# A change to a kernel

A Trainium2 kernel in raw Bass for eight cores. Each change is traced through the code before it is run; then its result is given, and at the end why.

## The inputs

From the reference program:

~~~python
kernel_name = 'mk_prb_d1_jaxref_1024_1c2c69'
def setup_inputs(seed: int = 0):
    np.random.seed(seed)
    _w = jnp.asarray
    def _L0_attn_setup():
        import jax, jax.numpy as jnp
        import numpy as np
        N_HEAD = 16
        key = jax.random.key(seed)
        k1, k2, k3, k4 = jax.random.split(key, 4)
        B, T, C = (2, 2048, 1024)
        x = jax.random.normal(k1, (B, T, C), dtype=jnp.float32)
        W_attn = jax.random.normal(k2, (C, 2 * C), dtype=jnp.float32) * 0.02
        b_attn = jax.random.normal(k3, (2 * C,), dtype=jnp.float32) * 0.02
        head_weights = jax.random.normal(k4, (N_HEAD, C), dtype=jnp.float32) * (1.0 / np.sqrt(C))
        return {'x': x, 'W_attn': W_attn, 'b_attn': b_attn, 'head_weights': head_weights}
    _L0_attn_in = _L0_attn_setup()
    def _L0_ffn_setup():
        import jax, jax.numpy as jnp
        import numpy as np
        B, S, H, E, F = (2, 2048, 1024, 8, 4096)
        key = jax.random.key(seed)
        k1, k2, k3, k4 = jax.random.split(key, 4)
        h = jax.random.normal(k1, (B, S, H), dtype=jnp.float32)
        Wr = jax.random.normal(k2, (H, E), dtype=jnp.float32) / np.sqrt(H)
        W1 = jax.random.normal(k3, (E, H, F), dtype=jnp.float32) / np.sqrt(H)
        W2 = jax.random.normal(k4, (E, F, H), dtype=jnp.float32) / np.sqrt(F)
        return {'h': h, 'Wr': Wr, 'W1': W1, 'W2': W2}
    _L0_ffn_in = _L0_ffn_setup()
    _d = {
        "L0_attn_x": _L0_attn_in["x"],
        "L0_attn_W_attn": _L0_attn_in["W_attn"],
        "L0_attn_b_attn": _L0_attn_in["b_attn"],
        "L0_attn_head_weights": _L0_attn_in["head_weights"],
        "L0_ffn_Wr": _L0_ffn_in["Wr"],
        "L0_ffn_W1": _L0_ffn_in["W1"],
        "L0_ffn_W2": _L0_ffn_in["W2"],
    }
    _x0 = _d["L0_attn_x"]
    _d["L0_attn_x"] = jax.random.normal(jax.random.fold_in(jax.random.key(seed), 1), (4, 4096, 1024), dtype=_x0.dtype)
    del _x0
    return _d
~~~

## The kernel

This version passes the check below. Parts that the changes do not touch are left out, as marked.

~~~python
import contextlib
import numpy as np
import concourse.bass as bass
import concourse.mybir as mybir
from concourse.bass_utils import run_bass_kernel_spmd
F32 = mybir.dt.float32
BF16 = mybir.dt.bfloat16
I32 = mybir.dt.int32
AF = mybir.ActivationFunctionType
ALU = mybir.AluOpType
AX = mybir.AxisListType
P = 128
C = 1024
CG = 8
T_CORE = 2048
NSLOT = 16
HEADS = 16
HS = 64
E = 8
NEG = -1e9
BT = 256
NB = 4096 // BT + 7
NFC = 4
WROWS = E * NFC * P
NSTAGED = 256
BIG = 1.0e6
class Steps:
    def __init__(self, eng, sem):
        self.eng, self.sem, self.n = eng, sem, 0
    def mark(self, ins):
        ins.then_inc(self.sem, 1)
        self.n += 1
    def settle(self):
        self.eng.wait_ge(self.sem, self.n)
CHUNK = 12
def key_chunks(nst):
    out, at = [], 0
    left = -(-nst // CHUNK)
    while left:
        n = nst - at if left == 1 else -(-(nst - at) // (4 * left)) * 4
        out.append((at, n))
        at += n
        left -= 1
    return out
class Unit:
    def __init__(self, j, g0, G, first_of_slot, last_of_slot):
        self.j, self.g0, self.G = j, g0, G
        self.first_of_slot, self.last_of_slot = first_of_slot, last_of_slot
        self.nst = 2 * (j + 1)
        self.chunks = key_chunks(self.nst)
        self.nc = len(self.chunks)
        if self.nc == 1:
            m = max(1, CHUNK // self.nst)
            self.steps = [(i, min(m, G - i), 0) for i in range(0, G, m)]
        else:
            self.steps = [(i, 1, c) for i in range(G) for c in range(self.nc)]
    def col(self, i, c):
        return i * self.nc + c
def attention_units():
    out = []
    for j in range(NSLOT):
        G = 8 if j < 2 else 4 if j < 4 else 2 if j < 8 else 1
        for g0 in range(0, 8, G):
            out.append(Unit(j, g0, G, g0 == 0, g0 + G == 8))
    return out
def build_program():
    nc = bass.Bass("TRN2", target_bir_lowering=False)
    x_seq = nc.dram_tensor("x_seq", [4096, C], F32, kind="ExternalInput").ap()
    w_attn = nc.dram_tensor("w_attn", [C, 2 * C], F32, kind="ExternalInput").ap()
    b_attn = nc.dram_tensor("b_attn", [2 * C], F32, kind="ExternalInput").ap()
    head_w = nc.dram_tensor("head_w", [HEADS, C], F32, kind="ExternalInput").ap()
    wr_in = nc.dram_tensor("wr_in", [C, E], F32, kind="ExternalInput").ap()
    w1_in = nc.dram_tensor("w1_in", [E, C, 4096], F32, kind="ExternalInput").ap()
    w2_in = nc.dram_tensor("w2_in", [E, 4096, C], F32, kind="ExternalInput").ap()
    tri01 = nc.dram_tensor("tri01", [P, P], BF16, kind="ExternalInput").ap()
    iota01 = nc.dram_tensor("iota01", [P, P], BF16, kind="ExternalInput").ap()
    padv = nc.dram_tensor("padv", [P, 1], F32, kind="ExternalInput").ap()
    y_out = nc.dram_tensor("y_out", [T_CORE + BT, C], F32, kind="ExternalOutput").ap()
    q_scr = nc.dram_tensor("q_scratch", [NSLOT * P, C], BF16, kind="Internal").ap()
    hw_b = nc.dram_tensor("hw_bf16", [HEADS, C], BF16, kind="Internal").ap()
    w1_b = nc.dram_tensor("w1_bf16", [WROWS, 8 * C], BF16, kind="Internal").ap()
    w2_b = nc.dram_tensor("w2_bf16", [WROWS, 8 * C], BF16, kind="Internal").ap()
    xp = nc.dram_tensor("xp_scratch", [NB * BT, C], BF16, kind="Internal").ap()
    meta = nc.dram_tensor("meta_scratch", [NB * BT, 2], I32, kind="Internal").ap()
    ga = nc.alloc_sbuf_tensor
    xn_own = ga("xn_own", [P, NSLOT * C], BF16).ap()
    ident = ga("ident", [P, P], BF16).ap()
    iab_i = ga("iab_i", [P, 32], I32).ap()
    msrc = ga("msrc", [P, 64], I32).ap()
    widx = ga("widx", [P, NB * NFC], I32).ap()
    mt = ga("mt", [P, 4 * NB], I32).ap()
    zeros = ga("zeros", [P, C], BF16).ap()
    with contextlib.ExitStack() as attn_stk:
        def big(name, shape, dt):
            return attn_stk.enter_context(nc.sbuf_tensor(name, shape, dt)).ap()
        xn_oth = big("xn_oth", [P, 16 * C], BF16)
        k_fm = big("k_fm", [P, 8 * 4096], BF16)
        mask2 = big("mask2", [P, 2 * P], BF16)
        def xn_tile(pos):
            at = (pos // 2) * C
            return (xn_oth if pos % 2 else xn_own)[:, at:at + C]
        with contextlib.ExitStack() as stk:
            def sb(name, shape, dt):
                return stk.enter_context(nc.sbuf_tensor(name, shape, dt)).ap()
            def ps(name, shape, dt):
                return stk.enter_context(nc.psum_tensor(name, shape, dt)).ap()
            def sem(name):
                return stk.enter_context(nc.semaphore(name))
# ... lines 109 to 126 left out
            k8 = sb("k8", [P, P], F32)
            thr = sb("thr", [P, 64], F32)
            blk_no = sb("blk_no", [P, NB * E], F32)
            row_no = sb("row_no", [P, NB * NFC], F32)
            tri_s = x_st[0][:, 0:P]
            ones_f = x_st[0][:, P:2 * P]
            pre = [x_st[0][:, (2 + r) * P:(3 + r) * P] for r in range(2)]
# ... lines 134 to 136 left out
                                                   for k in range(8)]
            over = x_st[2][:, 0:64]
            later = x_st[2][:, 64:64 + NB * E]
            rows_f = x_st[2][:, 256:256 + NB * NFC]
            m1, m2, gs, grs, wa, wb = [x_st[3][:, 16 * k:16 * k + 16] for k in range(6)]
            iab_f = x_st[3][:, 96:128]
            tot, nblk, start = [x_st[3][:, 128 + E * k:136 + E * k] for k in range(3)]
# ... lines 144 to 171 left out
            with nc.Block() as block:
                @block.sync
                def _(e):
                    for t in range(36):
                        if t >= 4:
                            e.wait_ge(s_xn, t - 3)
                        if t < 32:
                            row = (t // 2 + 16 * (t % 2)) * P
                            e.dma_start(out=x_st[t % 4][:],
                                        in_=x_seq[row:row + P, :]).then_inc(s_x[t % 4], 16)
                        if t >= 4:
                            d = t - 4
                            ib, i = d // 4, d % 4
                            if ib >= 2 and i == 0:
                                e.wait_ge(s_blk, ib - 1)
                            e.dma_start_transpose(
                                out=xnT[ib % 2][:, i * C:(i + 1) * C]
                                .rearrange("q (g t) -> q g t", g=CG),
                                in_=xn_tile(d)).then_inc(s_xt[ib % 2], 16)
                @block.gpsimd
                def _(e):
                    e.memset(eps_t[:], 1e-5).then_inc(s_setup, 1)
                    for half, dest, s_w in ((1, wk_bf, s_wk), (0, wq_bf, s_wq)):
                        for cg in range(CG):
                            e.dma_start(out=dest[:, cg * C:(cg + 1) * C],
                                        in_=w_attn[cg * P:(cg + 1) * P,
                                                   half * C:(half + 1) * C]).then_inc(s_w, 16)
                        if half:
                            e.dma_start(out=tri_bf[:], in_=tri01).then_inc(s_const, 16)
                            e.dma_start(out=padv_sb[:], in_=padv).then_inc(s_const, 16)
                            e.dma_start(out=b_sb[:], in_=b_attn.rearrange("(g p) -> p g", p=P),
                                        allow_slow_non_contiguous=True).then_inc(s_const, 16)
                            e.dma_start(out=wr_bf[:].rearrange("q (g f) -> q g f", g=CG),
                                        in_=wr_in.rearrange("(g p) f -> p g f", p=P)
                                        ).then_inc(s_const, 16)
                    e.memset(ident[:], 0.0).then_inc(s_setup, 1)
                    e.wait_ge(s_setup, 2)
                    e.affine_select(out=ident[:], in_=ident[:], compare_op=ALU.not_equal,
                                    fill=1.0, base=0, pattern=[[-1, P]],
                                    channel_multiplier=1).then_inc(s_setup, 1)
                    e.dma_start(out=hw_b, in_=head_w).then_inc(s_hwb, 16)
                    mv3 = mt[:].rearrange("q (k w) -> q k w", w=2)
                    e.memset(zeros[:], 0.0)
                    e.memset(mt[:], 0).then_inc(s_setup, 1)
                    e.wait_ge(s_setup, 4)
                    e.iota(mv3[:, :, 0:1], [[0, NB], [P, 2], [0, 1]], base=T_CORE,
                           channel_multiplier=1).then_inc(s_setup, 1)
                    e.memset(msrc[:], 0).then_inc(s_setup, 1)
                    e.wait_ge(s_setup, 6)
                    e.dma_start(out=meta.rearrange("(k p) w -> p k w", p=P),
                                in_=mv3).then_inc(s_meta, 16)
                    e.iota(msrc[:].rearrange("q (k w) -> q k w", w=2)[:, :, 0:1],
                           [[P, NSLOT], [0, 2], [0, 1]], base=0,
                           channel_multiplier=1).then_inc(s_rconst, 1)
                    e.iota(k8[:], [[0, NSLOT], [-1, E]], base=E, channel_multiplier=0,
                           allow_small_or_imprecise_dtypes=True)
                    e.iota(thr[:], [[0, E], [BT, 8]], base=0, channel_multiplier=0,
                           allow_small_or_imprecise_dtypes=True)
                    e.iota(blk_no[:], [[1, NB], [0, E]], base=0, channel_multiplier=0,
                           allow_small_or_imprecise_dtypes=True)
                    e.iota(row_no[:], [[0, NB], [P, NFC]], base=0, channel_multiplier=1,
                           allow_small_or_imprecise_dtypes=True)
                    e.wait_ge(s_xn, 32)
                    e.memset(tri_s, 0.0).then_inc(s_rconst, 1)
                    e.wait_ge(s_rconst, 2)
                    e.memset(ones_f, 1.0).then_inc(s_rconst, 1)
                    e.affine_select(out=tri_s, in_=tri_s, compare_op=ALU.is_ge, fill=1.0,
                                    base=0, pattern=[[-1, P]],
                                    channel_multiplier=1).then_inc(s_rconst, 1)
                    e.wait_ge(s_hwb, 16)
                    e.wait_ge(s_meta, 16)
                @block.scalar
                def _(e):
                    def inverse_std(t):
                        e.wait_ge(s_var, t + 1)
                        e.activation(out=lnv[t % 2][:], in_=mv[t % 2][:, 1:2], func=AF.Ln,
                                     bias=eps_t[:]).then_inc(s_ln, 1)
                        e.wait_ge(s_ln, t + 1)
                        e.activation(out=rstd[t % 2][:], in_=lnv[t % 2][:], func=AF.Exp,
                                     scale=-0.5).then_inc(s_rstd, 1)
                    e.wait_ge(s_setup, 1)
                    for t in range(4):
                        inverse_std(t)
                    e.wait_ge(s_bias, 1)
                    for ib in range(8):
                        par = ib % 2
                        for g in range(CG):
                            if g % 2 == 0 and ib < 7:
                                inverse_std(4 * ib + 4 + g // 2)
                            e.wait_ge(s_k, 8 * ib + g + 1)
                            e.activation(out=k_fm[:, g * 4096 + ib * 512: g * 4096 + (ib + 1) * 512],
                                         in_=psK[g % 4][:], func=AF.Identity,
                                         bias=b_sb[:, 8 + g:9 + g]).then_inc(s_kev, 1)
                        if ib >= 2:
                            e.wait_ge(s_qo[par], 32 * (ib // 2))
                        for g in range(CG):
                            e.wait_ge(s_q, 8 * ib + g + 1)
                            e.activation(
                                out=q_st[par][:].rearrange("q (i g t) -> q i g t", i=2, g=CG)
                                [:, :, g, :],
                                in_=psQ[g % 2][:, 0:256].rearrange("q (i t) -> q i t", i=2),
                                func=AF.Identity, bias=bq8[:, g:g + 1],
                                scale=0.125).then_inc(s_qev, 1)
                        e.wait_ge(s_qev, 8 * ib + 8)
                        for i in range(2):
                            j = 2 * ib + i
                            e.dma_start(out=q_scr[j * P:(j + 1) * P, :],
                                        in_=q_st[par][:, i * C:(i + 1) * C]
                                        ).then_inc(s_qo[par], 16)
                    e.wait_ge(s_gz, 1)
                    e.activation(out=ex, in_=zs, func=AF.Exp).then_inc(s_gx, 1)
                    for r in range(2):
                        e.wait_ge(s_qo[r], 128)
                @block.vector
                def _(e):
# ... lines 287 to 313 left out
                    def by_slot(a):
                        return a.rearrange("q (p e) -> q p e", e=E)
                    def spread(a):
                        return a.rearrange("q (p e) -> q p e", e=1).broadcast_to((P, NSLOT, E))
# ... lines 318 to 341 left out
                    first_of(nse, m2)
                    e.tensor_tensor(ind, ind, nse, ALU.add).then_inc(s_sel, 1)
                    e.wait_ge(s_sel, 1)
                    st.mark(e.tensor_scalar(nse, ind, -1.0, -BIG, ALU.add, ALU.mult))
# ... lines 346 to 425 left out
                    st.mark(e.tensor_tensor(same[:, 1:NB], owner[:, 1:NB], owner[:, 0:NB - 1],
                                            ALU.is_equal))
                    st.settle()
                    st.mark(e.tensor_scalar_mul(owner, owner, float(NFC * P)))
                    st.settle()
                    st.mark(e.scalar_tensor_tensor(owner, same, 65536.0, owner, ALU.mult, ALU.add))
                    st.settle()
                    e.tensor_tensor(
                        widx[:].rearrange("q (b f) -> q b f", f=NFC),
                        row_no[:].rearrange("q (b f) -> q b f", f=NFC),
                        owner.rearrange("q (b f) -> q b f", f=1).broadcast_to((P, NB, NFC)),
                        ALU.add)
                @block.tensor
                def _(e):
                    for ib in range(8):
                        xv = xnT[ib % 2][:].rearrange("q (i g t) -> q i g t", i=4, g=CG)
                        e.wait_ge(s_xt[ib % 2], 64 * (ib // 2 + 1))
                        if ib == 0:
                            e.wait_ge(s_wk, 128)
                        for g in range(CG):
                            n = 8 * ib + g
                            if n >= 4:
                                e.wait_ge(s_kev, n - 3)
                            for cg in range(CG):
                                m = e.matmul(psK[g % 4][:],
                                             wk_bf[:, cg * C + g * P: cg * C + (g + 1) * P],
                                             xv[:, :, cg, :],
                                             start=(cg == 0), stop=(cg == CG - 1))
                            m.then_inc(s_k, 1)
                        if ib == 0:
                            e.wait_ge(s_wq, 128)
                            e.wait_ge(s_const, 64)
                        for g in range(CG):
                            n = 8 * ib + g
                            if n >= 2:
                                e.wait_ge(s_qev, n - 1)
                            for cg in range(CG):
                                m = e.matmul(psQ[g % 2][:, 0:256],
                                             wq_bf[:, cg * C + g * P: cg * C + (g + 1) * P],
                                             xv[:, 0:4:2, cg, :],
                                             start=(cg == 0), stop=(cg == CG - 1))
                            m.then_inc(s_q, 1)
                        for i in range(2):
                            j = 2 * ib + i
                            for cg in range(CG):
                                m = e.matmul(psZ[:, j * E:(j + 1) * E], xv[:, 2 * i, cg, :],
                                             wr_bf[:, cg * E:(cg + 1) * E],
                                             start=(cg == 0), stop=(cg == CG - 1))
                        m.then_inc(s_blk, 1)
                    e.wait_ge(s_kev, 64)
                    e.wait_ge(s_sel, 1)
                    e.matmul(psK[0][:, 0:P], tri_s, ind, start=True, stop=True)
                    e.matmul(psK[1][:, 0:P], ones_f, ind, start=True,
                             stop=True).then_inc(s_rank, 1)
        with contextlib.ExitStack() as stk:
            def sb(name, shape, dt):
                return stk.enter_context(nc.sbuf_tensor(name, shape, dt)).ap()
            def ps(name, shape, dt):
                return stk.enter_context(nc.psum_tensor(name, shape, dt)).ap()
            def sem(name):
                return stk.enter_context(nc.semaphore(name))
# ... lines 487 to 493 left out
            probsT = [probsT_r[:, b * 4096:(b + 1) * 4096] for b in range(2)]
            q_slot = [q_r[:, r * C:(r + 1) * C] for r in range(2)]
            hw = [hw_r[:, r * C:(r + 1) * C] for r in range(4)]
            w1 = [k_fm[:, f * 8 * C:(f + 1) * 8 * C] for f in range(NFC)]
            w2 = [probs_r[0][:], probs_r[1][:], probsT_r[:], xn_oth[:, 0:8 * C]]
            xT = [q_r[:].rearrange("q (g t) -> q g t", g=CG),
                  hw_r[:, 0:2 * C].rearrange("q (g t) -> q g t", g=CG)]
# ... lines 501 to 526 left out
            s_xs = sem("b_xn_scattered")
            s_ms = sem("b_meta_scattered")
            s_mt = sem("b_meta_in")
            s_cv = [sem(f"b_weights_cast{r}") for r in range(4)]
            s_zero = sem("b_zero_rows")
            s_w1 = [sem(f"c_w1_in{f}") for f in range(NFC)]
            s_w2 = [sem(f"c_w2_in{f}") for f in range(NFC)]
            s_xT = [sem(f"c_xT_in{r}") for r in range(2)]
            s_hm = sem("c_hidden_mm")
# ... lines 536 to 540 left out
            NU = len(units)
# ... lines 542 to 547 left out
            def steps_at(u, sub):
                if u + 2 >= NU:
                    return []
                n = len(units[u + 2].steps)
                N = 8 * units[u].G
                return [k for k in range(n) if (2 * k + 1) * N // (2 * n) == sub]
            def parts(u):
                G = units[u].G
                for s in range(8 * G):
                    yield s, s // (4 * G), (s // 4) % G, (s // 2) % 2, s % 2
            with nc.Block() as block:
                order = [(u, hd) for u in range(NU) for hd in range(2 * units[u].G)]
                @block.sync
                def _(e):
                    def load_hw(lo, hi):
                        for n in range(lo, hi):
                            u, hd = order[n]
                            un = units[u]
                            h = 2 * (un.g0 + hd % un.G) + hd // un.G
                            if n >= 4:
                                e.wait_ge(s_ev, 2 * (n - 3))
                            e.dma_start(out=hw[n % 4],
                                        in_=hw_b[h:h + 1, :].broadcast_to((P, C))
                                        ).then_inc(s_hw[n % 4], 16)
                    def load_x(j):
                        e.dma_start(out=y_slot[j % 2][:],
                                    in_=x_seq[j * P:(j + 1) * P, :]).then_inc(s_yx[j % 2], 16)
# ... lines 575 to 578 left out
                    for u, un in enumerate(units):
# ... lines 580 to 588 left out
                        for b in range(2):
                            if u:
                                G = units[u - 1].G
# ... lines 592 to 598 left out
                            if u:
                                e.wait_ge(s_pc, pieces_to[u - 1] + 2 * units[u - 1].G * (b + 1))
                            e.dma_start_transpose(
                                out=probsT[b][:, 0:n * P].rearrange("q (n t) -> q n t", t=P),
# ... lines 603 to 607 left out
                        if 4 <= u < 4 + NB:
                            e.dma_start(
                                out=xp[(u - 4) * BT:(u - 3) * BT, :].rearrange(
                                    "(i p) c -> p i c", p=P),
                                in_=zeros[:].rearrange("p (i c) -> p i c", i=1)
                                .broadcast_to((P, 2, C))).then_inc(s_zero, 16)
                    for bk in range(NB):
                        if bk == 0:
                            e.wait_ge(s_xs, 32 * 16)
                            for b in range(2):
                                e.wait_ge(s_s[b], steps_to[NU])
                        elif bk == 1:
                            e.wait_ge(s_ev, pieces_to[NU])
                        else:
                            e.wait_ge(s_hm, 16 * (bk - 1))
                        e.dma_start_transpose(out=xT[bk % 2],
                                              in_=xp[bk * BT:(bk + 1) * BT, :]
                                              ).then_inc(s_xT[bk % 2], 16)
                @block.gpsimd
                def _(e):
                    def stage(k):
                        k -= NSTAGED
                        if k == 0:
                            e.wait_ge(s_zero, 16 * NB)
                        if 0 <= k < 32:
                            e.indirect_dma_start(
                                xp[0:NB * BT, :], bass.IndirectOffsetOnAxis(iab_i[:, k:k + 1], 0),
                                xn_own[:, (k % 16) * C:(k % 16 + 1) * C], None).then_inc(s_xs, 16)
                        elif k >= 32:
                            c = k - 32
                            at = 4 * (c % 16) + 2 * (c // 16)
                            e.indirect_dma_start(
                                meta[0:NB * BT, :], bass.IndirectOffsetOnAxis(iab_i[:, c:c + 1], 0),
                                msrc[:, at:at + 2], None).then_inc(s_ms, 16)
                        else:
                            c = k + NSTAGED
                            if c >= 4:
                                e.wait_ge(s_cv[c % 4], 16 * (c // 4))
                            x, r = c // 32, c % 32
                            if r < 16:
                                g, f = r // 2, 2 * (r % 2)
                                src = w1_in[x, g * P:(g + 1) * P, f * C:(f + 2) * C].rearrange(
                                    "p (f c) -> p f c", f=2)
                                dst = w1_b.rearrange("(x f p) c -> x p f c", x=E, f=NFC)[
                                    x, :, f:f + 2, g * C:(g + 1) * C]
                            else:
                                f, g = (r - 16) // 4, 2 * ((r - 16) % 4)
                                src = w2_in[x, (f * 8 + g) * P:(f * 8 + g + 2) * P, :].rearrange(
                                    "(g p) c -> p g c", p=P)
                                dst = w2_b.rearrange("(x f p) c -> x f p c", x=E, f=NFC)[
                                    x, f, :, g * C:(g + 2) * C].rearrange("p (g c) -> p g c", g=2)
                            e.dma_start(out=dst, in_=src).then_inc(s_cv[c % 4], 16)
                    staged = 0
                    NST = 64 + NSTAGED
                    last_row = e.to_reg(WROWS - 1)
                    def gather(n, which):
                        f = n % NFC
                        table, place, arrived = ((w1_b, w1, s_w1), (w2_b, w2, s_w2))[which]
                        e.indirect_dma_start(
                            place[f], None, table[0:WROWS, :],
                            bass.IndirectOffsetOnAxis(widx[:, n:n + 1], 0),
                            bounds_check=last_row, oob_is_err=False).then_inc(arrived[f], 16)
                    for u, un in enumerate(units):
                        y = y_slot[un.j % 2]
                        for s, b, i, half, part in parts(u):
# ... lines 673 to 680 left out
                            else:
                                e.wait_ge(s_add, n - 1)
                            e.tensor_tensor(dst, dst, y_head[n % 2][:], ALU.add).then_inc(s_add, 1)
                            done = tiles_to[u] + (s // 2 + 1) * un.nst // 2
                            goal = min(NST, NST * max(0, done - 96) // (tiles_to[NU] * 85 // 100))
                            while staged < goal:
                                stage(staged)
                                staged += 1
# ... lines 689 to 694 left out
                            e.dma_start(out=mt[:].rearrange("q (k w) -> q k w", w=2),
                                        in_=meta.rearrange("(k p) w -> p k w", p=P)
                                        ).then_inc(s_mt, 16)
                        if u + 2 < NU and units[u + 2].j == NSLOT - 1 and units[u + 2].g0 % 2:
                            f = units[u + 2].g0 // 2
                            if f == 0:
                                for r in range(4):
                                    e.wait_ge(s_cv[r], NSTAGED // 4 * 16)
                            for b in range(2):
                                e.wait_ge(s_s[b], steps_to[u + 3])
                            gather(f, 0)
                        if u == NU - 2:
                            for f in range(2):
                                for b in range(2):
                                    e.wait_ge(s_tr[b], 16 * (NU - 1 + f))
                                gather(f, 1)
                    e.wait_ge(s_pc, pieces_to[NU])
                    for f in (2, 3):
                        gather(f, 1)
                    for r in range(2):
                        e.wait_ge(s_yo[r], 16 * NSLOT // 2)
                    for n in range(-1, NFC * NB):
                        if n + 1 + NFC < NFC * NB:
                            e.wait_ge(s_hm, 4 * (n + 2))
                            gather(n + 1 + NFC, 0)
                        if n < 0:
                            continue
                        if n + NFC < NFC * NB:
                            e.wait_ge(s_sec, n + 1)
                            gather(n + NFC, 1)
                        if n % NFC == NFC - 1:
                            bk = n // NFC
                            for i in range(2):
                                at = 2 * bk + i
                                e.wait_ge(s_ye, 2 * at + 2)
                                if at:
                                    e.wait_ge(s_sa, 16 * at)
                                e.indirect_dma_start(
                                    y_out[0:T_CORE + BT, :],
                                    bass.IndirectOffsetOnAxis(mt[:, 2 * at:2 * at + 1], 0),
                                    yo[at % 4], None, compute_op=ALU.add).then_inc(s_sa, 16)
                    e.wait_ge(s_sa, 16 * 2 * NB)
                @block.tensor
                def _(e):
# ... lines 739 to 791 left out
                                mm.then_inc(s_pc, 1)
                    def hidden(n):
                        bk, f = n // NFC, n % NFC
                        e.wait_ge(s_w1[f], 16 * (bk + 1))
                        if f == 0:
                            e.wait_ge(s_xT[bk % 2], 16 * (bk // 2 + 1))
                        if n == 0:
                            for b in range(2):
                                e.wait_ge(s_ex[b], steps_to[NU])
                        for fs in range(8):
                            k = fs // 2
                            if n and fs % 2 == 0:
                                e.wait_ge(s_he, 4 * (n - 1) + k + 1)
                            for cg in range(CG):
                                mm = e.matmul(psM[k][:, (fs % 2) * BT:(fs % 2 + 1) * BT],
                                              w1[f][:, cg * C + fs * P: cg * C + (fs + 1) * P],
                                              xT[bk % 2][:, cg, :],
                                              start=(cg == 0), stop=(cg == CG - 1))
                            if fs % 2:
                                mm.then_inc(s_hm, 1)
                    def outputs(n):
                        bk, f = n // NFC, n % NFC
                        e.wait_ge(s_he, 4 * n + 4)
                        e.wait_ge(s_w2[f], 16 * (bk + 1))
                        if n == 0:
                            e.wait_ge(s_ev, pieces_to[NU])
                        elif f == 0:
                            e.wait_ge(s_ye, 4 * bk)
                        for i in range(2):
                            for half in range(2):
                                for fs in range(8):
                                    mm = e.matmul(psF[i][half],
                                                  hid[n % 2][:, fs * BT + i * P: fs * BT + (i + 1) * P],
                                                  w2[f][:, fs * C + half * 512: fs * C + (half + 1) * 512],
                                                  start=(f == 0 and fs == 0),
                                                  stop=(f == NFC - 1 and fs == 7))
                        mm.then_inc(s_sec, 1)
# ... lines 829 to 834 left out
                def _(e):
                    def exps(u, k):
                        un = units[u]
                        i0, m, c = un.steps[k]
                        n = steps_to[u] + k
                        c0, nt = un.chunks[c]
                        for b in range(2):
                            if k == 0 and u >= 2:
                                e.wait_ge(s_tr[b], 16 * (u - 1))
                            e.wait_ge(s_mx[b], n + 1)
                            for i in range(m):
                                col = un.col(i0 + i, c)
                                at = (i0 + i) * un.nst + c0
                                a = e.activation(out=probs[u % 2][b][:, at * P:(at + nt) * P],
                                                 in_=psS[b][:, i * nt * P:(i + 1) * nt * P],
                                                 func=AF.Exp, bias=nM[u % 3][b][:, col:col + 1],
                                                 accum_out=sm[u % 3][b][:, col:col + 1])
                            a.then_inc(s_ex[b], 1)
                        if un.nc > 1 and c == un.nc - 1:
                            lo, hi = un.col(i0, 0), un.col(i0, c)
                            for b in range(2):
                                e.activation(out=fs[u % 3][b][:, lo:hi], in_=nM[u % 3][b][:, lo:hi],
                                             func=AF.Exp, bias=nM[u % 3][b][:, hi:hi + 1],
                                             scale=-1.0).then_inc(s_f[b], 1)
                    for u in range(2):
                        for k in range(len(units[u].steps)):
                            exps(u, k)
                    for u in range(NU):
                        for s in range(8 * units[u].G):
                            for k in steps_at(u, s):
                                exps(u + 2, k)
                    e.wait_ge(s_yo[0], 16 * NSLOT // 2)
                    for n in range(NFC * NB):
                        if n >= 2:
                            e.wait_ge(s_sec, n - 1)
                        for k in range(4):
                            e.wait_ge(s_hm, 4 * n + k + 1)
                            e.activation(out=hid[n % 2][:, k * 512:(k + 1) * 512], in_=psM[k],
                                         func=AF.Relu).then_inc(s_he, 1)
                @block.vector
                def _(e):
                    st = Steps(e, s_step)
                    def maxima(u, k):
# ... lines 878 to 881 left out
                        for b in range(2):
# ... lines 883 to 886 left out
                            if c == 0:
                                e.reduce_max(dst, src, axis=AX.X, negate=True).then_inc(s_mx[b], 1)
                            else:
                                st.mark(e.reduce_max(nmt[b][:], src, axis=AX.X, negate=True))
                                st.settle()
                                e.wait_ge(s_mx[b], n)
                                e.tensor_tensor(dst, nmt[b][:], nM[u % 3][b][:, col - 1:col],
                                                ALU.min).then_inc(s_mx[b], 1)
                    def totals(u, k):
                        un = units[u]
# ... lines 897 to 971 left out
_CACHED = {}
def kernel(L0_attn_x, L0_attn_W_attn, L0_attn_b_attn, L0_attn_head_weights,
# ... lines 974 to 984 left out
    iota = np.tile(np.arange(P, dtype=np.float32), (P, 1)).astype(ml_dtypes.bfloat16)
# ... lines 986 to 1004 left out
        yo = np.asarray(res.results[c]["y_out"], dtype=np.float32)
# ... lines 1006 to 1010 left out
~~~

## The check

Each version is built for the chip and then run in the instruction-level simulator with its race detector on. The run must end, and the outputs must be finite and agree with the reference within bounds. A version can fail by a data race, a semaphore race, a deadlock, NaN or inf, wrong values, a read of memory that it has not written, or a refusal by the build. The simulator fills memory that was never written with NaN and refuses most reads of bytes that still belong to an earlier tile. The race detector takes semaphore waits and drains, with what follows from them, as order. Queue order serves between TensorE's matmuls and transposes, except in the row-tile case below; on another engine it does not order a compute instruction's write after an earlier compute instruction's read, whatever the distance. It also counts as data races, when nothing orders them, two engines on one PSUM bank and 32-partition quadrant, reads included; two matmuls from different row tiles of one tiling mode into one bank and quadrant; and two Pool instructions in which different Q7 cores both read or both write the same 16 partitions, the cores being counted from each operand's start partition. A wait on an engine's compute instruction covers its earlier compute instructions. Most reads of SBUF or PSUM bytes last written under another tensor's name are refused, padding included.

## Change 1, to the kernel above

~~~diff
--- before.py
+++ after.py
@@ -21,8 +21,8 @@
 BT = 256
 NB = 4096 // BT + 7
 NFC = 4
-WROWS = E * NFC * P
-NSTAGED = 256
+WG = 32
+WROWS = E * 2048
 BIG = 1.0e6
 class Steps:
     def __init__(self, eng, sem):
@@ -78,8 +78,6 @@
     y_out = nc.dram_tensor("y_out", [T_CORE + BT, C], F32, kind="ExternalOutput").ap()
     q_scr = nc.dram_tensor("q_scratch", [NSLOT * P, C], BF16, kind="Internal").ap()
     hw_b = nc.dram_tensor("hw_bf16", [HEADS, C], BF16, kind="Internal").ap()
-    w1_b = nc.dram_tensor("w1_bf16", [WROWS, 8 * C], BF16, kind="Internal").ap()
-    w2_b = nc.dram_tensor("w2_bf16", [WROWS, 8 * C], BF16, kind="Internal").ap()
     xp = nc.dram_tensor("xp_scratch", [NB * BT, C], BF16, kind="Internal").ap()
     meta = nc.dram_tensor("meta_scratch", [NB * BT, 2], I32, kind="Internal").ap()
     ga = nc.alloc_sbuf_tensor
@@ -87,9 +85,9 @@
     ident = ga("ident", [P, P], BF16).ap()
     iab_i = ga("iab_i", [P, 32], I32).ap()
     msrc = ga("msrc", [P, 64], I32).ap()
-    widx = ga("widx", [P, NB * NFC], I32).ap()
+    widx = ga("widx", [P, NB * WG], I32).ap()
     mt = ga("mt", [P, 4 * NB], I32).ap()
-    zeros = ga("zeros", [P, C], BF16).ap()
+    zeros = ga("zeros", [P, 512], BF16).ap()
     with contextlib.ExitStack() as attn_stk:
         def big(name, shape, dt):
             return attn_stk.enter_context(nc.sbuf_tensor(name, shape, dt)).ap()
@@ -127,7 +125,6 @@
             k8 = sb("k8", [P, P], F32)
             thr = sb("thr", [P, 64], F32)
             blk_no = sb("blk_no", [P, NB * E], F32)
-            row_no = sb("row_no", [P, NB * NFC], F32)
             tri_s = x_st[0][:, 0:P]
             ones_f = x_st[0][:, P:2 * P]
             pre = [x_st[0][:, (2 + r) * P:(3 + r) * P] for r in range(2)]
@@ -137,7 +134,7 @@
                                                    for k in range(8)]
             over = x_st[2][:, 0:64]
             later = x_st[2][:, 64:64 + NB * E]
-            rows_f = x_st[2][:, 256:256 + NB * NFC]
+            row_no = x_st[2][:, 256:256 + WG]
             m1, m2, gs, grs, wa, wb = [x_st[3][:, 16 * k:16 * k + 16] for k in range(6)]
             iab_f = x_st[3][:, 96:128]
             tot, nblk, start = [x_st[3][:, 128 + E * k:136 + E * k] for k in range(3)]
@@ -229,12 +226,14 @@
                            allow_small_or_imprecise_dtypes=True)
                     e.iota(blk_no[:], [[1, NB], [0, E]], base=0, channel_multiplier=0,
                            allow_small_or_imprecise_dtypes=True)
-                    e.iota(row_no[:], [[0, NB], [P, NFC]], base=0, channel_multiplier=1,
-                           allow_small_or_imprecise_dtypes=True)
                     e.wait_ge(s_xn, 32)
                     e.memset(tri_s, 0.0).then_inc(s_rconst, 1)
                     e.wait_ge(s_rconst, 2)
                     e.memset(ones_f, 1.0).then_inc(s_rconst, 1)
+                    e.iota(row_no[:, 0:16], [[1, 2], [2 * P, CG]], base=0, channel_multiplier=2,
+                           allow_small_or_imprecise_dtypes=True)
+                    e.iota(row_no[:, 16:32], [[P, 16]], base=0, channel_multiplier=1,
+                           allow_small_or_imprecise_dtypes=True)
                     e.affine_select(out=tri_s, in_=tri_s, compare_op=ALU.is_ge, fill=1.0,
                                     base=0, pattern=[[-1, P]],
                                     channel_multiplier=1).then_inc(s_rconst, 1)
@@ -426,14 +425,14 @@
                     st.mark(e.tensor_tensor(same[:, 1:NB], owner[:, 1:NB], owner[:, 0:NB - 1],
                                             ALU.is_equal))
                     st.settle()
-                    st.mark(e.tensor_scalar_mul(owner, owner, float(NFC * P)))
+                    st.mark(e.tensor_scalar_mul(owner, owner, 2048.0))
                     st.settle()
                     st.mark(e.scalar_tensor_tensor(owner, same, 65536.0, owner, ALU.mult, ALU.add))
                     st.settle()
                     e.tensor_tensor(
-                        widx[:].rearrange("q (b f) -> q b f", f=NFC),
-                        row_no[:].rearrange("q (b f) -> q b f", f=NFC),
-                        owner.rearrange("q (b f) -> q b f", f=1).broadcast_to((P, NB, NFC)),
+                        widx[:].rearrange("q (b f) -> q b f", f=WG),
+                        row_no.rearrange("q (b f) -> q b f", b=1).broadcast_to((P, NB, WG)),
+                        owner.rearrange("q (b f) -> q b f", f=1).broadcast_to((P, NB, WG)),
                         ALU.add)
                 @block.tensor
                 def _(e):
@@ -494,7 +493,7 @@
             probsT = [probsT_r[:, b * 4096:(b + 1) * 4096] for b in range(2)]
             q_slot = [q_r[:, r * C:(r + 1) * C] for r in range(2)]
             hw = [hw_r[:, r * C:(r + 1) * C] for r in range(4)]
-            w1 = [k_fm[:, f * 8 * C:(f + 1) * 8 * C] for f in range(NFC)]
+            w1 = [k_fm[:, r * 16 * C:(r + 1) * 16 * C] for r in range(2)]
             w2 = [probs_r[0][:], probs_r[1][:], probsT_r[:], xn_oth[:, 0:8 * C]]
             xT = [q_r[:].rearrange("q (g t) -> q g t", g=CG),
                   hw_r[:, 0:2 * C].rearrange("q (g t) -> q g t", g=CG)]
@@ -527,9 +526,8 @@
             s_xs = sem("b_xn_scattered")
             s_ms = sem("b_meta_scattered")
             s_mt = sem("b_meta_in")
-            s_cv = [sem(f"b_weights_cast{r}") for r in range(4)]
             s_zero = sem("b_zero_rows")
-            s_w1 = [sem(f"c_w1_in{f}") for f in range(NFC)]
+            s_w1 = [sem(f"c_w1_in{r}") for r in range(2)]
             s_w2 = [sem(f"c_w2_in{f}") for f in range(NFC)]
             s_xT = [sem(f"c_xT_in{r}") for r in range(2)]
             s_hm = sem("c_hidden_mm")
@@ -608,9 +606,9 @@
                         if 4 <= u < 4 + NB:
                             e.dma_start(
                                 out=xp[(u - 4) * BT:(u - 3) * BT, :].rearrange(
-                                    "(i p) c -> p i c", p=P),
+                                    "(p i) (h c) -> p (i h) c", p=P, h=2),
                                 in_=zeros[:].rearrange("p (i c) -> p i c", i=1)
-                                .broadcast_to((P, 2, C))).then_inc(s_zero, 16)
+                                .broadcast_to((P, 4, 512))).then_inc(s_zero, 16)
                     for bk in range(NB):
                         if bk == 0:
                             e.wait_ge(s_xs, 32 * 16)
@@ -626,7 +624,6 @@
                 @block.gpsimd
                 def _(e):
                     def stage(k):
-                        k -= NSTAGED
                         if k == 0:
                             e.wait_ge(s_zero, 16 * NB)
                         if 0 <= k < 32:
@@ -639,34 +636,33 @@
                             e.indirect_dma_start(
                                 meta[0:NB * BT, :], bass.IndirectOffsetOnAxis(iab_i[:, c:c + 1], 0),
                                 msrc[:, at:at + 2], None).then_inc(s_ms, 16)
-                        else:
-                            c = k + NSTAGED
-                            if c >= 4:
-                                e.wait_ge(s_cv[c % 4], 16 * (c // 4))
-                            x, r = c // 32, c % 32
-                            if r < 16:
-                                g, f = r // 2, 2 * (r % 2)
-                                src = w1_in[x, g * P:(g + 1) * P, f * C:(f + 2) * C].rearrange(
-                                    "p (f c) -> p f c", f=2)
-                                dst = w1_b.rearrange("(x f p) c -> x p f c", x=E, f=NFC)[
-                                    x, :, f:f + 2, g * C:(g + 1) * C]
-                            else:
-                                f, g = (r - 16) // 4, 2 * ((r - 16) % 4)
-                                src = w2_in[x, (f * 8 + g) * P:(f * 8 + g + 2) * P, :].rearrange(
-                                    "(g p) c -> p g c", p=P)
-                                dst = w2_b.rearrange("(x f p) c -> x f p c", x=E, f=NFC)[
-                                    x, f, :, g * C:(g + 2) * C].rearrange("p (g c) -> p g c", g=2)
-                            e.dma_start(out=dst, in_=src).then_inc(s_cv[c % 4], 16)
                     staged = 0
-                    NST = 64 + NSTAGED
+                    NST = 64
                     last_row = e.to_reg(WROWS - 1)
-                    def gather(n, which):
-                        f = n % NFC
-                        table, place, arrived = ((w1_b, w1, s_w1), (w2_b, w2, s_w2))[which]
+                    w1_rows = w1_in.rearrange("x c (r f) -> (x c r) f", f=2048)
+                    w2_rows = w2_in.rearrange("x (f i) c -> (x f) (i c)", i=2)
+                    def gather_w1(bk, r):
+                        for g in range(CG):
+                            at = bk * WG + r * CG + g
+                            e.indirect_dma_start(
+                                w1[r][:, g * 2048:(g + 1) * 2048], None, w1_rows[0:WROWS, :],
+                                bass.IndirectOffsetOnAxis(widx[:, at:at + 1], 0),
+                                bounds_check=last_row, oob_is_err=False).then_inc(s_w1[r], 16)
+                    def gather_w2(bk, f):
+                        for k in range(4):
+                            at = bk * WG + 16 + 4 * f + k
+                            e.indirect_dma_start(
+                                w2[f][:, k * 2048:(k + 1) * 2048], None, w2_rows[0:WROWS, :],
+                                bass.IndirectOffsetOnAxis(widx[:, at:at + 1], 0),
+                                bounds_check=last_row, oob_is_err=False).then_inc(s_w2[f], 16)
+                    def add_out(at):
+                        e.wait_ge(s_ye, 2 * at + 2)
+                        if at:
+                            e.wait_ge(s_sa, 16 * at)
                         e.indirect_dma_start(
-                            place[f], None, table[0:WROWS, :],
-                            bass.IndirectOffsetOnAxis(widx[:, n:n + 1], 0),
-                            bounds_check=last_row, oob_is_err=False).then_inc(arrived[f], 16)
+                            y_out[0:T_CORE + BT, :],
+                            bass.IndirectOffsetOnAxis(mt[:, 2 * at:2 * at + 1], 0),
+                            yo[at % 4], None, compute_op=ALU.add).then_inc(s_sa, 16)
                     for u, un in enumerate(units):
                         y = y_slot[un.j % 2]
                         for s, b, i, half, part in parts(u):
@@ -682,7 +678,7 @@
                                 e.wait_ge(s_add, n - 1)
                             e.tensor_tensor(dst, dst, y_head[n % 2][:], ALU.add).then_inc(s_add, 1)
                             done = tiles_to[u] + (s // 2 + 1) * un.nst // 2
-                            goal = min(NST, NST * max(0, done - 96) // (tiles_to[NU] * 85 // 100))
+                            goal = min(NST, NST * max(0, 2 * done - tiles_to[NU]) // (tiles_to[NU] * 3 // 4))
                             while staged < goal:
                                 stage(staged)
                                 staged += 1
@@ -695,44 +691,34 @@
                             e.dma_start(out=mt[:].rearrange("q (k w) -> q k w", w=2),
                                         in_=meta.rearrange("(k p) w -> p k w", p=P)
                                         ).then_inc(s_mt, 16)
-                        if u + 2 < NU and units[u + 2].j == NSLOT - 1 and units[u + 2].g0 % 2:
-                            f = units[u + 2].g0 // 2
-                            if f == 0:
-                                for r in range(4):
-                                    e.wait_ge(s_cv[r], NSTAGED // 4 * 16)
+                        if u + 2 < NU and units[u + 2].j == NSLOT - 1 and units[u + 2].g0 % 4 == 3:
                             for b in range(2):
                                 e.wait_ge(s_s[b], steps_to[u + 3])
-                            gather(f, 0)
+                            gather_w1(0, units[u + 2].g0 // 4)
                         if u == NU - 2:
                             for f in range(2):
                                 for b in range(2):
                                     e.wait_ge(s_tr[b], 16 * (NU - 1 + f))
-                                gather(f, 1)
+                                gather_w2(0, f)
                     e.wait_ge(s_pc, pieces_to[NU])
                     for f in (2, 3):
-                        gather(f, 1)
+                        gather_w2(0, f)
                     for r in range(2):
                         e.wait_ge(s_yo[r], 16 * NSLOT // 2)
                     for n in range(-1, NFC * NB):
-                        if n + 1 + NFC < NFC * NB:
+                        if n % 2 == 0 and n + 1 + NFC < NFC * NB:
                             e.wait_ge(s_hm, 4 * (n + 2))
-                            gather(n + 1 + NFC, 0)
+                            gather_w1((n + 1 + NFC) // NFC, (n + 1) % NFC // 2)
                         if n < 0:
                             continue
                         if n + NFC < NFC * NB:
                             e.wait_ge(s_sec, n + 1)
-                            gather(n + NFC, 1)
+                            gather_w2(n // NFC + 1, n % NFC)
                         if n % NFC == NFC - 1:
-                            bk = n // NFC
-                            for i in range(2):
-                                at = 2 * bk + i
-                                e.wait_ge(s_ye, 2 * at + 2)
-                                if at:
-                                    e.wait_ge(s_sa, 16 * at)
-                                e.indirect_dma_start(
-                                    y_out[0:T_CORE + BT, :],
-                                    bass.IndirectOffsetOnAxis(mt[:, 2 * at:2 * at + 1], 0),
-                                    yo[at % 4], None, compute_op=ALU.add).then_inc(s_sa, 16)
+                            add_out(2 * (n // NFC))
+                        elif n % NFC == 1 and n > NFC:
+                            add_out(2 * (n // NFC) - 1)
+                    add_out(2 * NB - 1)
                     e.wait_ge(s_sa, 16 * 2 * NB)
                 @block.tensor
                 def _(e):
@@ -792,7 +778,8 @@
                                 mm.then_inc(s_pc, 1)
                     def hidden(n):
                         bk, f = n // NFC, n % NFC
-                        e.wait_ge(s_w1[f], 16 * (bk + 1))
+                        if f % 2 == 0:
+                            e.wait_ge(s_w1[f // 2], 128 * (bk + 1))
                         if f == 0:
                             e.wait_ge(s_xT[bk % 2], 16 * (bk // 2 + 1))
                         if n == 0:
@@ -803,8 +790,9 @@
                             if n and fs % 2 == 0:
                                 e.wait_ge(s_he, 4 * (n - 1) + k + 1)
                             for cg in range(CG):
+                                at = cg * 2048 + (f % 2) * C + k * 2 * P + fs % 2
                                 mm = e.matmul(psM[k][:, (fs % 2) * BT:(fs % 2 + 1) * BT],
-                                              w1[f][:, cg * C + fs * P: cg * C + (fs + 1) * P],
+                                              w1[f // 2][:, at:at + 2 * P - 1:2],
                                               xT[bk % 2][:, cg, :],
                                               start=(cg == 0), stop=(cg == CG - 1))
                             if fs % 2:
@@ -812,7 +800,7 @@
                     def outputs(n):
                         bk, f = n // NFC, n % NFC
                         e.wait_ge(s_he, 4 * n + 4)
-                        e.wait_ge(s_w2[f], 16 * (bk + 1))
+                        e.wait_ge(s_w2[f], 64 * (bk + 1))
                         if n == 0:
                             e.wait_ge(s_ev, pieces_to[NU])
                         elif f == 0:
~~~

### Trace

1. Hunks in order.
- Constants: `NSTAGED` goes, `WG = 32` arrives, `WROWS` becomes 8·2048 = 16384.
- DRAM: `w1_b` and `w2_b` are removed.
- SBUF: `widx` is [128, 736] I32, `zeros` is [128, 512] BF16, and `row_no` moves into `x_st[2]` columns 256 to 287.
- Pool setup: two iotas into `row_no` follow the `ones_f` memset.
- Vector: `owner` is scaled by 2048 and `row_no` is broadcast over blocks.
- Second phase: `w1` becomes two 16·C halves of `k_fm`; `s_cv` is removed; `s_w1` has two entries.
- Sync: the zeroing of `xp` has a new view.
- Pool: staging holds only 64 scatters; gathers read fp32 inputs directly, 8 per w1 half and 4 per w2 quarter; output adds are spread out.
- Tensor: `hidden` waits 128 per block and reads with step 2; `outputs` waits 64.

2. Does each w1 index name the right row? `"x c (r f) -> (x c r) f"` with f=2048 gives row 2048x + 2c + r. The iota `[[1, 2], [2 * P, CG]]` with multiplier 2 writes r + 256g + 2p at column 8r+g. That is c = 128g+p. `at = bk * WG + r * CG + g` picks the same column. The largest value is 1+1792+254 = 2047, exact in fp32. All merged dims are contiguous, so the view is plain.

3. Does w2 pair with the strided w1 read? w2 row 2048x + 128(4f+k) + p holds F indices 1024f + 256k + 2p and the next one. It lands at `k*2048`, so chunk fs = 2k+i, partition p, holds F = 1024f+256k+2p+i. In `hidden`, `at` = 2048cg + 1024(f%2) + 256k + i, and `at:at + 2 * P - 1:2` has 128 columns. Column m of half f//2 is F = 1024f+256k+2m+i. Both sides use one permutation. For f=3, fs=7, cg=7: at = 14336+1024+768+1 = 16129, last column 16383, inside the 16384-wide half.

4. Does the skipping of repeated experts survive? A repeat adds 65536, above 16383, so `bounds_check=last_row` drops all rows and the old weights stay. Both halves and all four quarters are kept per expert, and nothing else overwrites them between blocks. Expert 7 ends at 14336+2047 = 16383, in bounds. The computation of `owner` is left out; the multiplier and bound grew by the same factor, 4.

5. Who orders `row_no`? `e.wait_ge(s_xn, 32)` precedes the iotas, so tile 30 in `x_st[2]` has been normalised. `over` uses columns 0–63 and `later` 64–247, so 256–287 lies beyond both, in the area formerly named `rows_f`. The vector wait on `s_rconst` is left out. Tensor reads the affine-selected `tri_s` after only `s_kev` and `s_sel`. Of those, `s_sel` can carry that order only if Vector has waited for the affine select's increment, the fourth. The iotas precede that instruction on Pool, and a wait on a compute instruction covers that engine's earlier compute instructions. The vector read of `row_no` comes later still. All Pool operands start at partition 0, so Q7 cores keep their own partitions.

6. Are the bytes of `xp` all zeroed? `"(p i) (h c) -> p (i h) c"` gives i=2, h=2, steps 1024 and 512, merging to four runs of 512. That is 128·4·512 = 256·1024 elements, the whole block. The source is 512 wide broadcast four times, written by the `zeros` memset. There are still 23 DMAs, so `16 * NB` fits.

7. Can staging starve or end late? The slot totals sum to 32·136 = 4352 tiles and the divisor is 3264. The first scatter comes at done ≥ 2202, in slot 11, unit 46 or later; zeroing is issued in units 4 to 26. The goal reaches 64 at done ≥ 3808, in unit 77. The former goal reached 320 at 3795, also in unit 77. The condition before the `mt` load is left out, but staging finishes in the same unit.

8. May w1 overwrite K at its first gather? w1[0] covers `k_fm` columns 0–16383, groups 0–3. It is gathered when unit u+2 has j=15, g0=3 (u=79), after `s_s[b] >= steps_to[u+3]`. w1[1], groups 4–7, waits for g0=7 at u=83. Each unit of G=1 handles one head pair, as the passing two-group halves did after g0=1, 3, 5, 7. The scoring lines are left out. The wait itself is the same as before, only later.

9. Main loop, w1. n=-1: `-1 % 2` is 1, no gather. n=0: `s_hm` ≥ 8 (hidden 0 and 1 done), gather block 1 half 0. n=2: ≥ 16, block 1 half 1. n=4: ≥ 24, block 2 half 0. n=86: ≥ 352, 91//4 = 22, half 1, the last. Every reader of a half is finished first, since matmuls complete in order. The waits 128·(bk+1) at f=0 and f=2 are full totals of eight DMAs. The next block's eight cannot start before that wait has passed, so no other increments can fill it. f=1 and f=3 follow on the same engine.

10. w2. n=0 waits `s_sec` ≥ 1 and gathers (1, 0); n=87 gathers (22, 3). Four DMAs give 64 per block, waited in full. The Trainium skill warns that shared semaphores pass early for intermediate counts; here only totals are waited on.

11. Output adds: 0 at n=3, 1 at n=5, 2 at n=7, … 43 at n=89, 44 at n=91, 45 after the loop. All 46 appear in order, as `wait_ge(s_sa, 16 * at)` needs. Could the delay deadlock? Four `yo` buffers need add at-4. For block bk that is at most add 2bk-3, issued at n = 4(bk-1)+1, which needs only outputs of block bk-1. Before add 2bk-1 at n=4bk+1, `s_sec` already implies `s_ye` ≥ 4bk. The writer's own wait on `s_sa` is left out; a four-deep one closes.

12. Operand legality. The gathers convert fp32 to bf16; the Trainium skill's DMA page allows a cast only from GpSimd, and SWDGE carries indirect DMAs. The table starts at offset 0, rows are contiguous, and the destination is 128 by 2048. The step-2 stationary operand is an ordinary free-dim step. Each weight is rounded to bf16 once, as before.

13. Space: `widx` grows 2576 bytes, `zeros` shrinks 1024, so the persistent part grows 1552; the first phase also drops 368. The total cannot be formed. Other uses of `zeros`, `rows_f` or `s_cv` in left-out lines cannot be seen; no printed line keeps one.

14. No fault found. The riskiest access is the w1 gather over a half still being read, closed by `e.wait_ge(s_hm, 4 * (n + 2))` on even n. What remains is the unseen space total and builder acceptance of a casting indirect gather. The forecast is a pass.

Verdict before the run: it passes the check (chance of passing: 80 in 100).

### Result

The version passed the check.

## Why change 1 passed

A near version deadlocked:

~~~text
DeadlockException: Deadlock detected!
simulate(): machine quiescent with 5 timeline(s) still parked — deadlock:
  Core 0: SP waits for DVE, DVE waits for PL, PL waits for SP.
  Core 0: SP is stuck at I-2408 (EventSemaphore, just before kernel.py:567): b_product_weighted (Sem150) is 86 and must be >= 88. DVE I-29632 (TensorScalarPtr, kernel.py:935) would add 1, but comes 2 instructions after I-29630, where DVE is stuck; 425 more instructions would add to it.
[cut]
~~~

From that version to this one:

~~~diff
--- before.py
+++ after.py
@@ -656,4 +656,12 @@
                                 bass.IndirectOffsetOnAxis(widx[:, at:at + 1], 0),
                                 bounds_check=last_row, oob_is_err=False).then_inc(s_w2[f], 16)
+                    def add_out(at):
+                        e.wait_ge(s_ye, 2 * at + 2)
+                        if at:
+                            e.wait_ge(s_sa, 16 * at)
+                        e.indirect_dma_start(
+                            y_out[0:T_CORE + BT, :],
+                            bass.IndirectOffsetOnAxis(mt[:, 2 * at:2 * at + 1], 0),
+                            yo[at % 4], None, compute_op=ALU.add).then_inc(s_sa, 16)
                     for u, un in enumerate(units):
                         y = y_slot[un.j % 2]
@@ -671,5 +679,5 @@
                             e.tensor_tensor(dst, dst, y_head[n % 2][:], ALU.add).then_inc(s_add, 1)
                             done = tiles_to[u] + (s // 2 + 1) * un.nst // 2
-                            goal = min(NST, NST * max(0, done - 96) // (tiles_to[NU] * 85 // 100))
+                            goal = min(NST, NST * max(0, 2 * done - tiles_to[NU]) // (tiles_to[NU] * 3 // 4))
                             while staged < goal:
                                 stage(staged)
@@ -708,14 +716,8 @@
                             gather_w2(n // NFC + 1, n % NFC)
                         if n % NFC == NFC - 1:
-                            bk = n // NFC
-                            for i in range(2):
-                                at = 2 * bk + i
-                                e.wait_ge(s_ye, 2 * at + 2)
-                                if at:
-                                    e.wait_ge(s_sa, 16 * at)
-                                e.indirect_dma_start(
-                                    y_out[0:T_CORE + BT, :],
-                                    bass.IndirectOffsetOnAxis(mt[:, 2 * at:2 * at + 1], 0),
-                                    yo[at % 4], None, compute_op=ALU.add).then_inc(s_sa, 16)
+                            add_out(2 * (n // NFC))
+                        elif n % NFC == 1 and n > NFC:
+                            add_out(2 * (n // NFC) - 1)
+                    add_out(2 * NB - 1)
                     e.wait_ge(s_sa, 16 * 2 * NB)
                 @block.tensor
~~~

The riskiest place is the cross-engine wait in `stage(0)`: Pool blocks on `e.wait_ge(s_zero, 16 * NB)`, that is 368, while SP issues the 23 zeroing DMAs only in units 4 to 26 (`if 4 <= u < 4 + NB`). Pool must not reach that wait before SP can get through those units, since SP's progress needs DVE and DVE's needs Pool.

In the passing version `max(0, 2 * done - tiles_to[NU])` together with the floor division keeps the goal at 0 until done is at least 2202, first reached as 2208 in unit 47. The near version kept the old formula with `NST` cut to 64. Its divisor is 3699, so the goal became 1 at done 154, first reached as 156 in unit 3. Pool then waited for DMAs that SP issues from unit 4 on.

The message shows that ring: SP waits for DVE, DVE for Pool, Pool for SP. SP's wait for 88 is likely `e.wait_ge(s_ev, 2 * (n - 3))` at n = 47, the last head of unit 3. The message as printed names no Pool line, but the changed `goal` acts on Pool only through `stage`, whose one wait is the one on `s_zero`. The `goal` expression decides it; the `add_out` hunks run after all units.

In the original kernel the same formula was safe because 256 weight casts came first, so Pool came to the `s_zero` wait only once done was at least 3067, first reached as 3080 in unit 64.

The trace in hindsight. The forecast was right. Step 7 decided it: scatters from done 2202 in slot 11, zeroing in units 4 to 26. It left the SP, DVE, Pool ring unnamed.

Step 11 is false for the last block: "Before add 2bk-1 at n=4bk+1, `s_sec` already implies `s_ye` ≥ 4bk". At n = 89, `n + NFC` is 93, so no `s_sec` wait runs; the last was 88, at n = 87, which implies only 84. `add_out(43)` itself waits for `s_ye` 88.

Step 8 calls the former two-group pieces of `k_fm` halves; they were quarters, and its conclusion does not change.

Steps 4, 5, 7, 8 and 11 rested partly on left-out lines. The run settles the doubts of steps 13 and 14 on space and on the casting gather, for the builder and simulator only; chip not run.

To carry over. When work is removed from a queue paced by a progress formula, recompute at which unit each remaining item is issued, and compare it with the unit in which another engine issues what that item waits for.
